# A change to a kernel

A Trainium2 kernel in raw Bass for eight cores. Each change is traced through the code before it is run; then its result is given, and at the end why.

## The inputs

From the reference program:

~~~python
kernel_name = 'mk_macaron_d1_jaxref_1024_c74e7c'
~~~

The reference program's inputs, by name, type and shape, before any split over the cores:

~~~text
L0_attn_x: float32 [8, 4096, 1024]
L0_attn_w: float32 [1024]
L0_attn_u: float32 [1024]
L0_attn_mix_k: float32 [1024]
L0_attn_mix_v: float32 [1024]
L0_attn_mix_r: float32 [1024]
L0_attn_Wk: float32 [1024, 1024]
L0_attn_Wv: float32 [1024, 1024]
L0_attn_Wr: float32 [1024, 1024]
L0_attn_Wo: float32 [1024, 1024]
L0_ffn_w_gate: float32 [4096, 1024]
L0_ffn_w_up: float32 [4096, 1024]
L0_ffn_w_down: float32 [1024, 4096]
~~~

## The kernel

This version passes the check below. Parts that the changes do not touch are left out, as marked.

~~~python
import contextlib
import numpy as np
import concourse.bass as bass
import concourse.mybir as mybir
from concourse.bass_utils import run_bass_kernel_spmd
F32 = mybir.dt.float32
BF16 = mybir.dt.bfloat16
F16 = mybir.dt.float16
F8 = mybir.dt.float8e4
ALU = mybir.AluOpType
ACT = mybir.ActivationFunctionType
AXX = mybir.AxisListType.X
P = 128
NEG = -1.0e30
RMAGIC = 12582912.0
HMAGIC = 1536.0
def _flat(t):
    return int(np.prod(t.shape[1:]))
def ap2(t, off, n, pcnt=P):
    return bass.AP(t, off, [[_flat(t), pcnt], [1, n]])
def ap3(t, off, d1, s1, d2, s2=1, pcnt=P):
    return bass.AP(t, off, [[_flat(t), pcnt], [s1, d1], [s2, d2]])
class Sig:
    def __init__(self, nc, ctx, name, table):
        self.sem = ctx.enter_context(nc.semaphore(name))
        self.n = 0
        self.whole = name in table
        self.at = table.setdefault(name, {})
    def tick(self, key=None, by=1):
        self.n += by
        if key is not None:
            self.at[key] = self.n
        return self.sem
    def val(self, key):
        return self.at[key] if self.whole else self.at.get(key, 1)
def build_pass(table, T, C, II):
    NCT = C // P
    TT = 512
    NSUB = TT // P
    NT = T // TT
    IW = 512
    NIW = II // IW
    NIC = II // P
    NST = NIW * NSUB
    ND = 8
    NJ = NIC // ND
    NW = 11
    NW0 = 5
    NFIRST = 3
    UB = 4096
    XW = TT + 16
    KD = 4
    NSLOT = NCT + 2
    SUM_BANK = (0, 1, 6)
    SLOT_FIRST = {0: 0, 1: 2, 2: 5, 3: 8, 4: 11, 5: 14, 6: 17, 7: 20, 8: 23, 9: 26}
    SLOT_LATER = {4: 0, 5: 5, 6: 10, 7: 15, 8: 20, 9: 24}
    nc = bass.Bass("TRN2", target_bir_lowering=False, dynamic_dma_scratch_size=1024)
    x_in = nc.dram_tensor("x", [T, C], F32, kind="ExternalInput").ap()
    out = nc.dram_tensor("out", [T, C], F32, kind="ExternalOutput").ap()
    wf_in = nc.dram_tensor("Wffn", [24, P, UB], F32, kind="ExternalInput").ap()
    wa_in = nc.dram_tensor("Watt", [16, P, UB // 2], F32, kind="ExternalInput").ap()
    prm_d = nc.dram_tensor("prm", [P, 5 * NCT], F32, kind="ExternalInput").ap()
    scr_f = nc.dram_tensor("scr_f", [24, P, UB], F8, kind="Internal").ap()
    scr_a = nc.dram_tensor("scr_a", [16, P, UB // 2], BF16, kind="Internal").ap()
    scr_x1 = nc.dram_tensor("scr_x1", [T, C], F32, kind="Internal").ap()
    scr_x2 = nc.dram_tensor("scr_x2", [T, C], F32, kind="Internal").ap()
    ctx = contextlib.ExitStack()
    with ctx:
        def sbt(name, shape, dt=F32):
            return ctx.enter_context(nc.sbuf_tensor(name, shape, dt))
        def sig(name):
            return Sig(nc, ctx, name, table)
        dv = sig("dve_done")
        ac = sig("act_done")
        pe = sig("pe_done")
        po = sig("pool_done")
        prm_in = sig("params_landed")
# ... lines 78 to 80 left out
        at_st = [sig(f"attn_chunk_stored{i}") for i in range(2)]
        w_in = [sig(f"unit_landed{i}") for i in range(NW)]
        x_ld = sig("x_landed")
        x_st = sig("x_stored")
# ... lines 85 to 87 left out
        psA = ctx.enter_context(nc.psum_tensor("psA", [P, 8, 512], F32))
        def psum(bank, n, pcnt=P):
            return ap2(psA, bank * 512, n, pcnt)
        prm = sbt("prm_sb", [P, 5 * NCT])
        wneg = sbt("wneg", [P, NCT])
# ... lines 93 to 114 left out
        dsc = [sbt(f"dsc{f}", [P, NSUB]) for f in range(2)]
        hm = sbt("hm", [P, NSUB, NIW // 2 + 1])
        ha = sbt("ha", [P, NSUB])
        wkd = sbt("wkd", [P, 1])
        prepd = sbt("prepd", [P, 1])
        hs = sbt("hs", [P, NSUB])
        xs = sbt("xs", [P, NSUB, C])
        xqT = sbt("xqT", [P, NCT, TT], F16)
        sctx = contextlib.ExitStack()
        def sb0(name, shape, dt=F32):
            return sctx.enter_context(nc.sbuf_tensor(name, shape, dt))
        atf = [sb0(f"atf{i}", [P, UB // 2]) for i in range(2)]
        atb = [sb0(f"atb{i}", [P, UB // 2], BF16) for i in range(2)]
        sctx.close()
        sctx = contextlib.ExitStack()
        atw = sb0("atw", [P, UB])
        junk = sb0("junk", [P, UB], F16)
        sctx.close()
        kvr_sb = [sbt(nm, [P, NCT, TT], F16) for nm in ("k_sb", "v_sb", "sr_sb")]
        k_sb, v_sb, sr_sb = kvr_sb
        sctx = contextlib.ExitStack()
        ring = [sb0(f"ring{i}", [P, UB // 2], BF16) for i in range(NW0)]
        gate = [sb0(f"gate{i}", [P, IW]) for i in range(4)]
        lctx = contextlib.ExitStack()
        cen0 = [lctx.enter_context(nc.sbuf_tensor(f"cen0{i}", [P, C], F32)) for i in range(NSUB)]
        xq0 = [lctx.enter_context(nc.sbuf_tensor(f"xq0{i}", [P, C], F16)) for i in range(NSUB)]
        lctx.close()
        hbuf = sb0("hbuf", [P, NSUB, II], F16)
        wctx = contextlib.ExitStack()
        def sb1(name, shape, dt=F32):
            return wctx.enter_context(nc.sbuf_tensor(name, shape, dt))
        wch = [ap2(sb1(f"wch{i}", [P, UB]), 0, UB) for i in range(6)] + [ap2(atw, 0, UB), ap2(xs, 0, UB)]
        qf = sb1("qf", [P, UB], F16)
        q8 = [sb1(f"q8{i}", [P, UB], F8) for i in range(2)]
        wctx.close()
        ring += [sb0(f"ring{i}", [P, UB // 2], BF16) for i in range(NW0, NW)]
        ring8 = [r.bitcast(F8) for r in ring]
        hqT = sb0("hqT", [P, NIC, TT], F16)
        xnT = sb0("xnT", [P, NCT, XW], BF16)
        lrp = [sb0(f"lrp{i}", [P, NCT, TT], BF16) for i in range(2)]
        rwk = lrp[1]
        wctx = contextlib.ExitStack()
        ob = sb1("ob", [P, TT + 1])
        pb = sb1("pb", [P, TT + 1])
        qb = sb1("qb", [P, TT + 1])
        bv = sb1("bv", [P, TT])
        eb = [sb1(f"eb{i}", [P, 3, TT]) for i in range(2)]
        dn = [sb1(f"dn{i}", [P, TT]) for i in range(2)]
        nm = [sb1(f"nm{i}", [P, TT]) for i in range(2)]
        wctx.close()
        wctx = contextlib.ExitStack()
        cen = [sb1(f"cen{i}", [P, C]) for i in range(NSUB)]
        xq = [sb1(f"xq{i}", [P, C], F16) for i in range(NSUB)]
        xn = [sb1(f"xn{i}", [P, C], BF16) for i in range(NSUB)]
        wctx.close()
        sctx.close()
        units = []
        for r in range(NT + 1):
            if r < NT:
                units += [("gu0", r, k) for k in range(2 * NIW)]
            if r >= 1:
                units += [("wo", r - 1, k) for k in range(4)]
            if r < NT:
                units += [("dn0", r, k) for k in range(ND)]
            if r >= 1:
                units += [("gu1", r - 1, k) for k in range(2 * NIW)]
            if r < NT:
                units += [("kvr", r, k) for k in range(12)]
            if r >= 1:
                units += [("dn1", r - 1, k) for k in range(ND)]
        unit_no = {u: n for n, u in enumerate(units)}
        N0 = 2 * NIW
        def slot(n):
            return n % NW0 if n < N0 else (5, 6, 7, 8, 9, 10, 1, 2, 3, 4, 0)[(n - N0) % NW]
        def before(n):
            if n < N0:
                return n - NW0
            return N0 - NW0 + n - N0 - (NW - NW0) if n < N0 + NW else n - NW
        def unit_src(ph, k):
            if ph in ("gu0", "gu1"):
                return scr_f[(k % 2) * 8 + k // 2, :, :]
            if ph in ("dn0", "dn1"):
                return scr_f[16 + k, :, :]
            if ph == "kvr":
                return scr_a[k, :, :]
            return scr_a[12 + k, :, :]
        def x_rows(t, i):
            return bass.AP(t.tensor, i * TT * C, [[C, P], [P * C, NSUB], [1, C]])
        def sync_prog(e):
            e.dma_start(prm[:], prm_d[:, :]).then_inc(prm_in.tick("all", 16), 16)
            e.dma_start(xs[:], x_rows(x_in, 0)).then_inc(x_ld.tick(("lnx", 0), 16), 16)
            def chunk(m):
                e.dma_start(wch[m % 8], wf_in[m, :, :]).then_inc(ch_in[m % 8].tick(m, 16), 16)
            def ternary_store(m):
                e.wait_ge(dv.sem, dv.val(("tern", m)))
                e.dma_start(scr_f[m, :, :], q8[m % 2][:]).then_inc(q8_st[m % 2].tick(m, 16), 16)
            def turn_xq(f, t, src=xq):
                for sub in range(NSUB):
                    e.wait_ge(dv.sem, dv.val(("xq", f, t, sub)))
                    e.dma_start_transpose(ap3(xqT, sub * P, NCT, TT, P), src[sub][:]
                                          ).then_inc(xqT_in[sub].tick((f, t), 16), 16)
            def turn_xn(t):
                for sub in range(NSUB):
                    e.wait_ge(dv.sem, dv.val(("xn", t, sub)))
                    e.dma_start_transpose(ap3(xnT, 16 + sub * P, NCT, XW, P), xn[sub][:]
                                          ).then_inc(xnT_in[sub].tick(t, 16), 16)
            def turn_hq(f, t, sub):
                e.wait_ge(dv.sem, dv.val(("hq", f, t, sub)))
                e.dma_start_transpose(ap3(hqT, sub * P, NIC, TT, P), ap2(hbuf, sub * II, II)
                                      ).then_inc(hqT_in[sub].tick((f, t), 16), 16)
            def after(ph, t, k):
                if ph in ("gu0", "gu1"):
                    f = int(ph == "gu1")
                    if k == 2 * NIW - 3:
                        turn_hq(f, t, 0)
                    if k == 2 * NIW - 2:
                        turn_hq(f, t, 1)
                    if k == 2 * NIW - 1:
                        turn_hq(f, t, 2)
                        turn_hq(f, t, 3)
                if ph == "dn0" and t >= 1 and k == 4:
                    turn_xq(1, t - 1)
                if ph == "wo" and t == NT - 1 and k == 3:
                    turn_xq(1, t)
                if ph == "gu0" and t == 0 and k == 15:
                    e.dma_start(xs[:], x_rows(x_in, 0)).then_inc(x_ld.tick(("d1", 0), 16), 16)
                if ph == "dn0" and t == 0 and k == ND - 1:
                    turn_xn(0)
                if ph == "gu1" and t + 1 < NT and k == 3:
                    turn_xn(t + 1)
                if ph == "kvr" and t + 1 < NT and k == 11:
                    turn_xq(0, t + 1)
                if ph == "gu0" and k == 1 and t >= 2:
                    e.wait_ge(dv.sem, dv.val(("dev", 1, t - 2, NSUB - 1)))
                    e.dma_start(x_rows(out, t - 2), xs[:]).then_inc(x_st.tick(("out", t - 2), 16), 16)
                if ph == "gu0" and k == 6 and t >= 1:
                    if t >= 2:
                        e.wait_ge(x_st.sem, x_st.val(("out", t - 2)))
                    else:
                        e.wait_ge(dv.sem, dv.val(("xread", 0, t)))
                    e.dma_start(xs[:], x_rows(scr_x1, t - 1)).then_inc(x_ld.tick(("wo", t - 1), 16), 16)
                if ph == "dn0" and k == 1 and t >= 1:
                    e.wait_ge(dv.sem, dv.val(("x2", t - 1, NSUB - 1)))
                    e.dma_start(x_rows(scr_x2, t - 1), xs[:]).then_inc(x_st.tick(("x2", t - 1), 16), 16)
                if ph == "dn0" and k == 5 and t >= 1:
                    e.wait_ge(dv.sem, dv.val(("xread", 1, t - 1)))
                    e.wait_ge(x_st.sem, x_st.val(("x2", t - 1)))
                    e.dma_start(xs[:], x_rows(x_in, t)).then_inc(x_ld.tick(("d1", t), 16), 16)
                r = t + 1 if ph == "gu1" else t
                if r < NT and ((ph == "gu1" and k == 1) or (ph == "kvr" and r == 0 and k == 0)):
                    e.wait_ge(dv.sem, dv.val(("dev", 0, r, NSUB - 1)))
                    e.dma_start(x_rows(scr_x1, r), xs[:]).then_inc(x_st.tick(("x1", r), 16), 16)
                if r + 1 < NT and ((ph == "gu1" and k == 10) or (ph == "kvr" and r == 0 and k == 3)):
                    e.wait_ge(dv.sem, dv.val(("xn", r, NSUB - 1)))
                    e.wait_ge(x_st.sem, x_st.val(("x1", r)))
                    e.dma_start(xs[:], x_rows(x_in, r + 1)).then_inc(x_ld.tick(("lnx", r + 1), 16), 16)
                if ph == "dn1" and t < NT - 1 and k == 1:
                    if t + 2 < NT:
                        e.wait_ge(dv.sem, dv.val(("xread", 0, t + 2)))
                    else:
                        e.wait_ge(dv.sem, dv.val(("xn", t + 1, NSUB - 1)))
                        e.wait_ge(x_st.sem, x_st.val(("x1", t + 1)))
                    e.wait_ge(x_st.sem, x_st.val(("x2", t)))
                    e.dma_start(xs[:], x_rows(scr_x2, t)).then_inc(x_ld.tick(("d2", t), 16), 16)
                if ph == "dn1" and t == NT - 2 and k == ND - 1:
                    e.wait_ge(dv.sem, dv.val(("dev", 1, t, NSUB - 1)))
                    e.dma_start(x_rows(out, t), xs[:]).then_inc(x_st.tick(("out", t), 16), 16)
                    e.wait_ge(x_st.sem, x_st.val(("out", t)))
                    e.dma_start(xs[:], x_rows(scr_x1, t + 1)).then_inc(x_ld.tick(("wo", t + 1), 16), 16)
            used_up = [0]
            def unit_load(n):
                ph, t, k = units[n]
                if before(n) >= 0:
                    e.wait_ge(pe.sem, pe.val(("unit", before(n))))
                    while used_up[0] <= before(n):
                        used_up[0] += 1
                        after(*units[used_up[0] - 1])
                if t == 0 and ph in ("gu0", "dn0"):
                    m = (k % 2) * 8 + k // 2 if ph == "gu0" else 16 + k
                    e.wait_ge(q8_st[m % 2].sem, q8_st[m % 2].val(m))
                if ph in ("kvr", "wo") and t == 0:
                    a = k + (12 if ph == "wo" else 0)
                    e.wait_ge(at_st[a % 2].sem, at_st[a % 2].val(a))
                dst = ring[slot(n)] if ph in ("kvr", "wo") else ring8[slot(n)]
                e.dma_start(dst[:], unit_src(ph, k)).then_inc(w_in[slot(n)].tick(n, 16), 16)
            for m in range(7):
                chunk(m)
            e.wait_ge(dv.sem, dv.val(("xread", 0, 0)))
            chunk(7)
            for m in range(16):
                if m < 8:
                    e.wait_ge(dv.sem, dv.val(("t1", m)))
                    chunk(m + 8)
                ternary_store(m)
                if m == 0:
                    turn_xq(0, 0, xq0)
                if 9 <= m <= 11:
                    unit_load(2 * (m - 9))
                    if m < 11:
                        unit_load(2 * (m - 9) + 1)
            for n in range(NW0, N0):
                unit_load(n)
                if n >= 11:
                    ternary_store(n + 5)
            for m in range(21, 24):
                ternary_store(m)
            e.wait_ge(dv.sem, dv.val("prep"))
            for n in range(N0, len(units)):
                unit_load(n)
            for n in range(len(units) - NW, len(units)):
                e.wait_ge(pe.sem, pe.val(("unit", n)))
                after(*units[n])
            e.wait_ge(dv.sem, dv.val(("dev", 1, NT - 1, NSUB - 1)))
            e.dma_start(x_rows(out, NT - 1), xs[:]).then_inc(x_st.tick(("out", NT - 1), 16), 16)
            e.wait_ge(x_st.sem, x_st.val(("out", NT - 1)))
        def gpsimd_prog(e):
            def own():
                e.wait_ge(po.sem, po.n)
            e.memset(mhalf[:], -0.5).then_inc(po.tick(), 1)
            def root(key):
                e.wait_ge(dv.sem, dv.val(("var", key)))
                var = ap3(mv, 1, NSUB, 2, 1)
                e.tensor_scalar(ve[:], var, 1.0e-5, None, ALU.add).then_inc(po.tick(), 1)
                own()
                e.tensor_tensor(ry[:], ve[:], mhalf[:], ALU.pow).then_inc(po.tick(), 1)
                own()
                e.tensor_tensor(rt[:], ry[:], ry[:], ALU.mult).then_inc(po.tick(), 1)
                own()
                e.tensor_tensor(rt[:], rt[:], ve[:], ALU.mult).then_inc(po.tick(), 1)
                own()
                e.tensor_scalar(rt[:], rt[:], -0.5, 1.5, ALU.mult, ALU.add).then_inc(po.tick(), 1)
                own()
                e.tensor_tensor(rstd[:], ry[:], rt[:], ALU.mult).then_inc(po.tick(("rstd", key)), 1)
            def cast(a):
                e.wait_ge(at_in[a % 2].sem, at_in[a % 2].val(a))
                if a >= 2:
                    e.wait_ge(at_st[a % 2].sem, at_st[a % 2].val(a - 2))
                e.tensor_copy(atb[a % 2][:], atf[a % 2][:]).then_inc(po.tick(("cast", a)), 1)
# ... lines 353 to 362 left out
        def scalar_prog(e):
            def own():
                e.wait_ge(ac.sem, ac.n)
            e.wait_ge(prm_in.sem, prm_in.val("all"))
            e.activation(wneg[:], ap2(prm, 0, NCT), ACT.Exp).then_inc(ac.tick("wexp"), 1)
            def abs_sum(m):
                e.wait_ge(ch_in[m % 8].sem, ch_in[m % 8].val(m))
                own()
                e.activation(junk[:], wch[m % 8], ACT.Abs, accum_out=red[:, m:m + 1]
                             ).then_inc(ac.tick(("abs", m)), 1)
            def scaled(m):
                if m % 8 == 0:
                    e.wait_ge(dv.sem, dv.val(("winv", m // 8)))
                if m % 2 and m < 16:
                    e.wait_ge(dv.sem, dv.val(("abs", m)))
                own()
                e.activation(wch[m % 8], wch[m % 8], ACT.Identity, bias=magic[:],
                             scale=winv[:, m // 8:m // 8 + 1]).then_inc(ac.tick(("scaled", m)), 1)
            for nb in range(0, 8, 2):
                abs_sum(nb)
            for m in range(8):
                scaled(m)
                if m in (2, 4, 6):
                    abs_sum(m + 6)
            abs_sum(14)
            def down_chunk(m):
                e.wait_ge(dv.sem, dv.val(("t1", m - 8)))
                e.dma_start(wch[m % 8], wf_in[m, :, :]).then_inc(ch_in[m % 8].tick(m, 16), 16)
            for m in range(8, 11):
                scaled(m)
            down_chunk(16)
            def prep_side(n):
                if n < 7:
                    down_chunk(17 + n)
                if n < 5:
                    scaled(11 + n)
                elif n < 19 and (n - 5) % 2 == 0:
                    abs_sum(16 + (n - 5) // 2)
                elif n == 18:
                    abs_sum(23)
                elif 20 <= n < 28:
                    scaled(16 + n - 20)
            def cast_load(a):
                if a >= 2:
                    e.wait_ge(po.sem, po.val(("cast", a - 2)))
                e.dma_start(atf[a % 2][:], wa_in[a, :, :]).then_inc(at_in[a % 2].tick(a, 16), 16)
            def cast_store(a):
                e.wait_ge(po.sem, po.val(("cast", a)))
                e.dma_start(scr_a[a, :, :], atb[a % 2][:]).then_inc(at_st[a % 2].tick(a, 16), 16)
            gate_free = [0] * 4
            def wkv_slot(t, i):
                if i < NCT:
                    b = i % 2
                    e.wait_ge(dv.sem, dv.val(("A", t, i)))
                    e.activation(ap2(eb[b], 0, 2 * TT), ap2(eb[b], 0, 2 * TT), ACT.Exp
                                 ).then_inc(ac.tick(), 1)
                if 1 <= i <= NCT:
                    b = (i - 1) % 2
                    e.wait_ge(dv.sem, dv.val(("B", t, i - 1)))
                    e.activation(dn[b][:], dn[b][:], ACT.Ln, bias=ones[:, 0:1]).then_inc(ac.tick(), 1)
                    own()
                    e.activation(dn[b][:], dn[b][:], ACT.Exp, scale=-1.0
                                 ).then_inc(ac.tick(("rec", t, i - 1)), 1)
                if i < NCT:
                    b = i % 2
                    e.activation(ap2(eb[b], 2 * TT, TT), ap2(eb[b], 2 * TT, TT), ACT.Sigmoid
                                 ).then_inc(ac.tick(("ex", t, i)), 1)
            def gu(f, t, side=None):
                for n in range(NST):
                    iw, sub = n // NSUB, n % NSUB
                    e.wait_ge(pe.sem, pe.val(("g", f, t, n)))
                    if gate_free[n % 4]:
                        e.wait_ge(dv.sem, gate_free[n % 4])
                    e.activation(gate[n % 4][:], psum(2 * (n % 4), IW), ACT.Silu,
                                 scale=gsc[f][:, sub:sub + 1]).then_inc(ac.tick(("gate", f, t, n)), 1)
                    gate_free[n % 4] = dv.val(("h", f, t, n))
                    if side is not None:
                        side(n)
            for r in range(NT + 1):
                s0 = KD if r >= 2 else 0
                starts = SLOT_LATER if r >= 2 else SLOT_FIRST
                def wkv_side(n):
                    for i in range(s0, NCT + 1):
                        if starts[i + 1] == n:
                            wkv_slot(r - 1, i)
                if r < NT:
                    gu(0, r, wkv_side if r >= 1 else prep_side)
                else:
                    for i in range(s0, NCT + 1):
                        wkv_slot(r - 1, i)
                if r >= 1:
                    gu(1, r - 1)
                if r == 0:
                    cast_load(0)
                    cast_load(1)
                    for a in range(16):
                        cast_store(a)
                        if a + 2 < 16:
                            cast_load(a + 2)
                    for i in range(2):
                        e.wait_ge(at_st[i].sem, at_st[i].val(14 + i))
                if r < NT:
                    for m in range(3):
                        for dch in range(NCT):
                            e.wait_ge(pe.sem, pe.val(("kvr", r, m, dch)))
                            e.activation(ap2(kvr_sb[m], dch * TT, TT), psum((m * NCT + dch) % 8, TT),
                                         ACT.Sigmoid if m == 2 else ACT.Copy
                                         ).then_inc(ac.tick(("kvr", r, m, dch)), 1)
                if 1 <= r < NT:
                    for i in range(KD):
                        wkv_slot(r, i)
        def vector_prog(e):
            def own():
                e.wait_ge(dv.sem, dv.n)
            e.memset(ones[:], 1.0).then_inc(dv.tick("ones"), 1)
            e.memset(magic[:], RMAGIC).then_inc(dv.tick(), 1)
            e.memset(stO[:], NEG).then_inc(dv.tick(), 1)
            e.memset(stP[:], 0.0).then_inc(dv.tick(), 1)
            e.memset(stQ[:], 0.0).then_inc(dv.tick(), 1)
            e.wait_ge(ac.sem, ac.val("wexp"))
            e.tensor_scalar(wneg[:], wneg[:], -1.0, None, ALU.mult).then_inc(dv.tick(), 1)
            def abs_sum(m):
                e.wait_ge(ch_in[m % 8].sem, ch_in[m % 8].val(m))
                e.tensor_reduce(red[:, m:m + 1], wch[m % 8], AXX, ALU.add,
                                apply_absolute_value=True).then_inc(dv.tick(("abs", m)), 1)
            def weight_mean(oi):
                e.wait_ge(ac.sem, ac.val(("abs", 8 * oi + (7 if oi == 2 else 6))))
                own()
                e.tensor_reduce(acc[:, oi:oi + 1], red[:, 8 * oi:8 * oi + 8], AXX, ALU.add
                                ).then_inc(dv.tick(("acc", oi)), 1)
                e.wait_ge(pe.sem, pe.val(("sum", oi)))
                e.tensor_scalar(wmean[:, oi:oi + 1], psum(SUM_BANK[oi], 1), 1.0 / (C * II), 1.0e-5,
                                ALU.mult, ALU.max).then_inc(dv.tick(("summed", oi)), 1)
                own()
                e.reciprocal(winv[:, oi:oi + 1], wmean[:, oi:oi + 1]).then_inc(dv.tick(("winv", oi)), 1)
                if oi < 2:
                    e.tensor_scalar(wk127[:, oi:oi + 1], wmean[:, oi:oi + 1], 1.0 / 127.0, None,
                                    ALU.mult).then_inc(dv.tick(), 1)
                else:
                    e.tensor_scalar(wkd[:], wmean[:, 2:3], 0.5, None, ALU.mult).then_inc(dv.tick(), 1)
            def ternary(m):
                b = m % 2
                own()
                e.wait_ge(ac.sem, ac.val(("scaled", m)))
                e.tensor_scalar(qf[:], wch[m % 8], RMAGIC, 1.0, ALU.subtract, ALU.min
                                ).then_inc(dv.tick(("t1", m)), 1)
                own()
                if m >= 2:
                    e.wait_ge(q8_st[b].sem, q8_st[b].val(m - 2))
                e.tensor_scalar(q8[b][:], qf[:], -1.0, None, ALU.max, saturate=False
                                ).then_inc(dv.tick(("tern", m)), 1)
            def prep_rest():
                for m in range(10, 16):
                    ternary(m)
                    yield
                for _ in range(12):
                    yield
                weight_mean(2)
                yield
                for m in range(16, 24):
                    ternary(m)
                    yield
                for i in range(2):
                    e.wait_ge(q8_st[i].sem, q8_st[i].val(22 + i))
                e.memset(prepd[:], 0.0).then_inc(dv.tick("prep"), 1)
            def stats(key):
                for sub in range(NSUB):
                    for j in range(2):
                        e.bn_stats(st6[:, sub, 6 * j:6 * j + 6], ap2(xs, sub * C + 512 * j, 512)
                                   ).then_inc(dv.tick(), 1)
                    yield
                own()
                for sub in range(NSUB):
                    e.bn_aggr(mv[:, sub, :], ap3(st6, sub * 12, 2, 6, 6)
                              ).then_inc(dv.tick(("var", key)), 1)
                yield
            def ln_quant(f, t, cen=cen, xq=xq):
                for _ in stats(("q", f, t)):
                    pass
                own()
                for sub in range(NSUB):
                    e.tensor_scalar(cen[sub][:], ap2(xs, sub * C, C), mv[:, sub, 0:1], None,
                                    ALU.subtract).then_inc(dv.tick(("xread", f, t)), 1)
                own()
                for sub in range(NSUB):
                    e.tensor_reduce(amax[:, sub:sub + 1], cen[sub][:], AXX, ALU.max,
                                    apply_absolute_value=True).then_inc(dv.tick(), 1)
                own()
                e.wait_ge(po.sem, po.val(("rstd", ("q", f, t))))
                e.tensor_tensor(amax[:], amax[:], rstd[:], ALU.mult).then_inc(dv.tick(), 1)
# ... lines 553 to 587 left out
            def ln_attn(t):
                r_now[0] = t
                own()
                if t:
                    e.tensor_copy(ap3(xnT, 15, NCT, XW, 1), ap3(xnT, 15 + TT, NCT, XW, 1)
                                  ).then_inc(dv.tick(), 1)
                else:
                    e.memset(ap3(xnT, 15, NCT, XW, 1), 0.0).then_inc(dv.tick(), 1)
                yield from stats(("n", t))
# ... lines 597 to 657 left out
            def wkv_C(t, ct):
                b = ct % 2
                own()
                e.wait_ge(ac.sem, ac.val(("rec", t, ct)))
                e.tensor_tensor(nm[b][:], nm[b][:], dn[b][:], ALU.mult).then_inc(dv.tick(), 1)
                own()
                e.tensor_tensor(ap2(rwk, ct * TT, TT), nm[b][:], ap2(sr_sb, ct * TT, TT), ALU.mult
                                ).then_inc(dv.tick(("rwk", t)), 1)
                yield
            def wkv_begin(t):
                e.wait_ge(ac.sem, ac.val(("kvr", t, 2, NCT - 1)))
                if t + 1 < NT:
                    for sub in range(NSUB):
                        e.wait_ge(xqT_in[sub].sem, xqT_in[sub].val((0, t + 1)))
                own()
            def wkv_slot(t, i):
                if i == 0:
                    wkv_begin(t)
                if i < NCT:
                    yield from wkv_A(t, i)
                if 1 <= i <= NCT:
                    yield from wkv_B(t, i - 1)
                if i >= 2:
                    yield from wkv_C(t, i - 2)
            def wkv(t, i0, i1):
                for i in range(i0, i1):
                    yield from wkv_slot(t, i)
            def wkv_paced(t, starts, pace):
                step = 0
                for i, at in starts.items():
                    while step < at:
                        yield
                        step += 1
                    k = 0
                    for _ in wkv_slot(t, i):
                        k += 1
                        if k % pace == 0:
                            yield
                            step += 1
# ... lines 697 to 712 left out
            def gu(f, t, bg, pace):
                for n in range(NST):
                    iw, sub = n // NSUB, n % NSUB
                    if iw == 0 and turned_before:
                        e.wait_ge(hqT_in[sub].sem, hqT_in[sub].val(turned_before[-1]))
                    e.wait_ge(pe.sem, pe.val(("u", f, t, n)))
                    e.wait_ge(ac.sem, ac.val(("gate", f, t, n)))
                    e.scalar_tensor_tensor(ap2(hbuf, sub * II + iw * IW, IW), psum(2 * (n % 4) + 1, IW),
                                           usc[f][:, sub:sub + 1], gate[n % 4][:], ALU.mult, ALU.mult
                                           ).then_inc(dv.tick(("h", f, t, n)), 1)
                    if iw % 2 and iw < NIW - 1:
                        own()
                        e.tensor_reduce(hm[:, sub, iw // 2:iw // 2 + 1],
                                        ap2(hbuf, sub * II + (iw - 1) * IW, 2 * IW), AXX, ALU.max,
                                        apply_absolute_value=True).then_inc(dv.tick(), 1)
                    if iw >= NIW - 2:
                        own()
                        c = NIW // 2 - 1 + iw - (NIW - 2)
                        e.tensor_reduce(hm[:, sub, c:c + 1], ap2(hbuf, sub * II + iw * IW, IW), AXX,
                                        ALU.max, apply_absolute_value=True).then_inc(dv.tick(), 1)
                    if iw == NIW - 1:
                        quant_h(f, t, sub)
                    for _ in range(pace):
                        next(bg, None)
                turned_before.append((f, t))
                for _ in bg:
                    pass
            turned_before = []
            def down_out(f, t):
                for sub in range(NSUB):
                    e.wait_ge(pe.sem, pe.val(("dn", f, t, sub)))
                    e.scalar_tensor_tensor(ap2(xs, sub * C, C), psum(2 * sub, C), dsc[f][:, sub:sub + 1],
                                           ap2(xs, sub * C, C), ALU.mult, ALU.add
                                           ).then_inc(dv.tick(("dev", f, t, sub)), 1)
            e.wait_ge(x_ld.sem, x_ld.val(("lnx", 0)))
            ln_quant(0, 0, cen0, xq0)
            for nb in range(1, 8, 2):
                abs_sum(nb)
            weight_mean(0)
            for m in range(8):
                ternary(m)
                if m in (3, 5, 7):
                    abs_sum(m + 6)
            abs_sum(15)
            weight_mean(1)
            own()
            e.tensor_scalar(gsc[0][:], amax[:], wk127[:, 0:1], None, ALU.mult).then_inc(dv.tick("gsc0"), 1)
            e.tensor_scalar(usc[0][:], amax[:], wk127[:, 1:2], None, ALU.mult).then_inc(dv.tick(), 1)
            for m in range(8, 10):
                ternary(m)
            for sub in range(NSUB):
                e.wait_ge(xqT_in[sub].sem, xqT_in[sub].val((0, 0)))
            for r in range(NT + 1):
                s0 = KD if r >= 2 else 0
                if r < NT:
                    gu(0, r, prep_rest() if r == 0 else wkv_paced(r - 1, SLOT_FIRST, 3) if r == 1
                       else wkv_paced(r - 1, SLOT_LATER, 2), 1)
                else:
                    for _ in wkv(r - 1, s0, NSLOT):
                        pass
                if r >= 1:
                    e.wait_ge(x_ld.sem, x_ld.val(("wo", r - 1)))
                    for sub in range(NSUB):
                        e.wait_ge(pe.sem, pe.val(("wo", r - 1, sub)))
                        e.tensor_tensor(ap2(xs, sub * C, C), psum(2 * sub, C), ap2(xs, sub * C, C), ALU.add
                                        ).then_inc(dv.tick(("x2", r - 1, sub)), 1)
# ... lines 779 to 784 left out
                if r >= 1:
                    gu(1, r - 1, ln_attn(r) if r < NT else iter(()), 3)
                elif r < NT:
                    for _ in ln_attn(r):
                        pass
                if r < NT:
                    e.wait_ge(pe.sem, pe.val(("kvr", r, 0, NCT - 1)))
                    for _ in lerp(2, lrp[0]):
                        pass
# ... lines 794 to 802 left out
        def tensor_prog(e):
            e.wait_ge(dv.sem, dv.val("ones"))
            def weight_sum(oi):
                e.wait_ge(dv.sem, dv.val(("acc", oi)))
                e.matmul(psum(SUM_BANK[oi], 1), ones[:], acc[:, oi:oi + 1], start=True, stop=True
                         ).then_inc(pe.tick(("sum", oi)), 1)
            weight_sum(0)
            weight_sum(1)
# ... lines 811 to 813 left out
            def bank(b):
                if dv_out[b]:
                    e.wait_ge(dv.sem, dv_out[b])
                if ac_out[b]:
                    e.wait_ge(ac.sem, ac_out[b])
                dv_out[b] = ac_out[b] = 0
                return b
            def landed(u):
                n = unit_no[u]
                e.wait_ge(w_in[slot(n)].sem, w_in[slot(n)].val(n))
                return slot(n)
            def used(u):
                pe.at[("unit", unit_no[u])] = pe.n
            def gu(f, t):
                ph = f"gu{f}"
                for iw in range(NIW):
                    for sub in range(NSUB):
                        n = iw * NSUB + sub
                        b = 2 * (n % 4)
                        if iw == 0:
                            e.wait_ge(xqT_in[sub].sem, xqT_in[sub].val((f, t)))
                        for j, nm_ in ((0, "g"), (1, "u")):
                            s = landed((ph, t, 2 * iw + j)) if sub == 0 else slot(unit_no[(ph, t, 2 * iw + j)])
                            bank(b + j)
                            for ct in range(NCT):
                                mm = e.matmul(psum(b + j, IW), ap2(xqT, ct * TT + sub * P, P),
                                              bass.AP(ring8[s], ct * IW, [[UB, P], [1, IW]]),
                                              start=(ct == 0), stop=(ct == NCT - 1))
                            mm.then_inc(pe.tick((nm_, f, t, n)), 1)
                            if sub == NSUB - 1:
                                used((ph, t, 2 * iw + j))
                        ac_out[b] = ac.val(("gate", f, t, n))
                        dv_out[b + 1] = dv.val(("h", f, t, n))
                        if f == 0 and t == 0 and n == 18:
                            bank(6)
                            weight_sum(2)
                            dv_out[6] = dv.val(("summed", 2))
            def down(f, t):
                ph = f"dn{f}"
                def block(k, sub):
                    s = slot(unit_no[(ph, t, k)])
                    for j in range(NJ):
                        for cw in range(2):
                            mm = e.matmul(psum(2 * sub + cw, 512),
                                          ap2(hqT, (k * NJ + j) * TT + sub * P, P),
                                          bass.AP(ring8[s], j * C + cw * 512, [[UB, P], [1, 512]]),
                                          start=(k == 0 and j == 0), stop=(k == ND - 1 and j == NJ - 1))
                    mm.then_inc(pe.tick(("dn", f, t, sub)), 1)
                    if sub == NSUB - 1:
                        used((ph, t, k))
                for sub in range(NSUB):
                    e.wait_ge(hqT_in[sub].sem, hqT_in[sub].val((f, t)))
                    bank(2 * sub)
                    bank(2 * sub + 1)
                    for k in range(NFIRST):
                        if sub == 0:
                            landed((ph, t, k))
                        block(k, sub)
                for k in range(NFIRST, ND):
                    landed((ph, t, k))
                    for sub in range(NSUB):
                        block(k, sub)
                for sub in range(NSUB):
                    dv_out[2 * sub] = dv_out[2 * sub + 1] = dv.val(("dev", f, t, sub))
            def kvr(t):
                for m in range(3):
                    e.wait_ge(dv.sem, dv.val(("lerp", m, t)))
                    for k in range(4):
                        s = landed(("kvr", t, m * 4 + k))
                        for j in range(2):
                            dch = k * 2 + j
                            b = bank((m * NCT + dch) % 8)
                            for ct in range(NCT):
                                mm = e.matmul(psum(b, TT), ap2(ring[s], (j * NCT + ct) * P, P),
                                              ap2(lrp[m % 2], ct * TT, TT),
                                              start=(ct == 0), stop=(ct == NCT - 1))
                            mm.then_inc(pe.tick(("kvr", t, m, dch)), 1)
                            ac_out[b] = ac.val(("kvr", t, m, dch))
                        used(("kvr", t, m * 4 + k))
            def wo(t):
                e.wait_ge(dv.sem, dv.val(("rwk", t)))
                for k in range(4):
                    s = landed(("wo", t, k))
                    for sub in range(NSUB):
# ... lines 898 to 900 left out
                        for j in range(2):
                            for cw in range(2):
                                mm = e.matmul(psum(2 * sub + cw, 512),
                                              ap2(rwk, (k * 2 + j) * TT + sub * P, P),
                                              ap2(ring[s], j * C + cw * 512, 512),
                                              start=(k == 0 and j == 0), stop=(k == 3 and j == 1))
                        mm.then_inc(pe.tick(("wo", t, sub)), 1)
                    used(("wo", t, k))
                for sub in range(NSUB):
# ... lines 910 to 923 left out
        with nc.Block() as block:
# ... lines 925 to 928 left out
            block.tensor(tensor_prog)
    return nc
def build_nc(T=4096, C=1024, II=4096):
    table = {}
    build_pass(table, T, C, II)
    return build_pass(table, T, C, II)
def kernel(L0_attn_x, L0_attn_w, L0_attn_u, L0_attn_mix_k, L0_attn_mix_v,
           L0_attn_mix_r, L0_attn_Wk, L0_attn_Wv, L0_attn_Wr, L0_attn_Wo,
           L0_ffn_w_gate, L0_ffn_w_up, L0_ffn_w_down):
    x = np.ascontiguousarray(np.asarray(L0_attn_x, dtype=np.float32))
    B, T, C = x.shape
    II = int(L0_ffn_w_gate.shape[0])
    def rows_units(w):
        w = np.asarray(w, np.float32).reshape(8, 512, 8, 128)
        return w.transpose(0, 3, 2, 1).reshape(8, 128, 4096)
    def cols_units(w, n):
        w = np.asarray(w, np.float32).reshape(C, n, -1, 128)
        return w.transpose(1, 3, 2, 0).reshape(n, 128, -1)
    def proj_units(w):
        w = np.asarray(w, np.float32).reshape(4, 2, 128, 8, 128)
        return w.transpose(0, 4, 1, 3, 2).reshape(4, 128, 2048)
    prm = np.stack([np.asarray(p, np.float32).reshape(C // 128, 128).T
                    for p in (L0_attn_w, L0_attn_u, L0_attn_mix_k, L0_attn_mix_v, L0_attn_mix_r)],
# ... lines 952 to 963 left out
    outp = np.stack([np.asarray(res.results[b]["out"], dtype=np.float32)
                     for b in range(B)], axis=0)
    return np.ascontiguousarray(outp)
~~~

## The check

Each version is built for the chip and then run in the instruction-level simulator with its race detector on. The run must end, and the outputs must be finite and agree with the reference within bounds. A version can fail by a data race, a semaphore race, a deadlock, NaN or inf, wrong values, a read of memory that it has not written, or a refusal by the build. The simulator fills memory that was never written with NaN and refuses most reads of bytes that still belong to an earlier tile.

## Change 1, to the kernel above

~~~diff
--- before.py
+++ after.py
@@ -183,9 +183,9 @@
             if r >= 1:
                 units += [("dn1", r - 1, k) for k in range(ND)]
         unit_no = {u: n for n, u in enumerate(units)}
-        N0 = 2 * NIW
+        N0 = 2 * NIW + ND
         def slot(n):
-            return n % NW0 if n < N0 else (5, 6, 7, 8, 9, 10, 1, 2, 3, 4, 0)[(n - N0) % NW]
+            return n % NW0 if n < N0 else (5, 6, 7, 8, 9, 10, 4, 0, 1, 2, 3)[(n - N0) % NW]
         def before(n):
             if n < N0:
                 return n - NW0
@@ -236,7 +236,8 @@
                     turn_xq(1, t - 1)
                 if ph == "wo" and t == NT - 1 and k == 3:
                     turn_xq(1, t)
-                if ph == "gu0" and t == 0 and k == 15:
+                if ph == "dn0" and t == 0 and k == 0:
+                    e.wait_ge(dv.sem, dv.val(("t1", 23)))
                     e.dma_start(xs[:], x_rows(x_in, 0)).then_inc(x_ld.tick(("d1", 0), 16), 16)
                 if ph == "dn0" and t == 0 and k == ND - 1:
                     turn_xn(0)
@@ -282,13 +283,15 @@
                     e.wait_ge(x_st.sem, x_st.val(("out", t)))
                     e.dma_start(xs[:], x_rows(scr_x1, t + 1)).then_inc(x_ld.tick(("wo", t + 1), 16), 16)
             used_up = [0]
+            def progress(n):
+                e.wait_ge(pe.sem, pe.val(("unit", n)))
+                while used_up[0] <= n:
+                    used_up[0] += 1
+                    after(*units[used_up[0] - 1])
             def unit_load(n):
                 ph, t, k = units[n]
                 if before(n) >= 0:
-                    e.wait_ge(pe.sem, pe.val(("unit", before(n))))
-                    while used_up[0] <= before(n):
-                        used_up[0] += 1
-                        after(*units[used_up[0] - 1])
+                    progress(before(n))
                 if t == 0 and ph in ("gu0", "dn0"):
                     m = (k % 2) * 8 + k // 2 if ph == "gu0" else 16 + k
                     e.wait_ge(q8_st[m % 2].sem, q8_st[m % 2].val(m))
@@ -312,12 +315,16 @@
                     unit_load(2 * (m - 9))
                     if m < 11:
                         unit_load(2 * (m - 9) + 1)
-            for n in range(NW0, N0):
+            for n in range(NW0, 2 * NIW):
                 unit_load(n)
-                if n >= 11:
-                    ternary_store(n + 5)
-            for m in range(21, 24):
-                ternary_store(m)
+            for k in range(ND):
+                ternary_store(16 + k)
+                if k == 1:
+                    unit_load(2 * NIW)
+                    unit_load(2 * NIW + 1)
+                    progress(2 * NIW - 1)
+                if k >= 2:
+                    unit_load(2 * NIW + k)
             e.wait_ge(dv.sem, dv.val("prep"))
             for n in range(N0, len(units)):
                 unit_load(n)
@@ -396,12 +403,14 @@
                     down_chunk(17 + n)
                 if n < 5:
                     scaled(11 + n)
-                elif n < 19 and (n - 5) % 2 == 0:
-                    abs_sum(16 + (n - 5) // 2)
-                elif n == 18:
-                    abs_sum(23)
-                elif 20 <= n < 28:
-                    scaled(16 + n - 20)
+                if n in (8, 10, 13, 15, 18, 20, 23, 25):
+                    abs_sum(16 + (8, 10, 13, 15, 18, 20, 23, 25).index(n))
+                if n == 27:
+                    scaled(16)
+                    scaled(17)
+                if n == NST - 1:
+                    for m in range(18, 24):
+                        scaled(m)
             def cast_load(a):
                 if a >= 2:
                     e.wait_ge(po.sem, po.val(("cast", a - 2)))
@@ -515,13 +524,16 @@
                 for m in range(10, 16):
                     ternary(m)
                     yield
-                for _ in range(12):
+                for _ in range(20):
                     yield
                 weight_mean(2)
                 yield
-                for m in range(16, 24):
+                ternary(16)
+                ternary(17)
+                for _ in range(5):
+                    yield
+                for m in range(18, 24):
                     ternary(m)
-                    yield
                 for i in range(2):
                     e.wait_ge(q8_st[i].sem, q8_st[i].val(22 + i))
                 e.memset(prepd[:], 0.0).then_inc(dv.tick("prep"), 1)
@@ -844,7 +856,7 @@
                                 used((ph, t, 2 * iw + j))
                         ac_out[b] = ac.val(("gate", f, t, n))
                         dv_out[b + 1] = dv.val(("h", f, t, n))
-                        if f == 0 and t == 0 and n == 18:
+                        if f == 0 and t == 0 and n == 26:
                             bank(6)
                             weight_sum(2)
                             dv_out[6] = dv.val(("summed", 2))
~~~

### Trace

1. Hunks in order.
 - `N0` goes from 16 to 24, with a new slot table; this touches `ring` and `before`.
 - The "d1" load of `xs` moves from `gu0` k=15 to `dn0` k=0, behind a wait on `("t1", 23)`.
 - `progress(n)` is split out of `unit_load`: it waits on `pe`, then runs the `after` actions.
 - The sync loop interleaves `ternary_store(16+k)` with loads of units 16..23, and calls `progress(15)` at k=1.
 - ACT `prep_side` moves the `abs_sum` of chunks 16..23 to n=8..25, `scaled(16)` and `scaled(17)` to n=27, and `scaled(18..23)` to n=31.
 - DVE `prep_rest` uses 20 idle yields, then `weight_mean(2)`, ternary 16 and 17, 5 yields, and 18..23.
 - PE `weight_sum(2)` moves from n=18 to n=26, in bank 6.

2. Slots. For n<24 the slot is n%5. For n=24..29 slots 5..10 are new. For n=30 the slot is 4 and `before` = 24-5+30-24-6 = 19, with 19%5=4. n=31..34 give slots 0,1,2,3 and before 20..23, with residues 0,1,2,3. From n=35, `before` is n-11 and the table has period 11. Every reuse waits for the unit that last held the slot, so this closes.

3. PE and DVE around the third weight sum. DVE's `next(bg)` number q runs after h(q-1). Calls 1..6 run ternary 10..15 (n=0..5), calls 7..26 idle (n=6..25), and call 27 (n=26) runs `weight_mean(2)`. It waits for ACT's `abs(23)`, issued at n=25. PE issues g and u of n=26 before `weight_sum(2)`, so h(26) can happen. n=26 uses banks 4 and 5. Bank 6 was last used by n=23, and `bank(6)` waits for gate 23. n=27 uses bank 6 and waits for "summed". `scaled(16)` follows gate 27. No cycle and no bank conflict here.

4. Does the sync queue deadlock? Stores 16 and 17 need ternary 16 and 17, run in call 28 (n=27), fed by `scaled(16)` and `scaled(17)` at n=27. At k=1 come units 16 and 17 (before 11 and 12), then `progress(15)`, which needs only PE's `gu(0,0)`. Ternary 18 needs store 16, and ternary 20 needs store 18, which comes at k=2. At k=5 store 21 goes out, then `unit_load(21)` waits for unit 16, whose `after` waits on t1(23). Ternary 22 needs store 20, made at k=4, so t1(23) is reachable. Units 16..18, which `down` needs first, are loaded by k=2. At k=7 store 23 releases "prep". The queue runs to its end.

5. What does `progress(15)` issue early? `after` for `gu0` k=13 runs `turn_hq(0,0,0)`, k=14 runs sub 1, and k=15 runs subs 2 and 3. Each waits only on `("hq", f, t, sub)` and DMAs into `ap3(hqT, sub * P, NIC, TT, P)`. Before the change, unit 13's `after` was reached by `unit_load(24)`, which stood after `e.wait_ge(dv.sem, dv.val("prep"))`. Now it runs at k=1, before chunks 18..23 are stored.

6. Whose bytes are under `hqT`? `wctx.close()` frees `wch0..5`, `qf` and `q8`; then `ring5..10`, `hqT`, `xnT` and `lrp` are allocated from the same start. In bytes per partition from that start:
 - `wch0` 0..16384, `wch1` ..32768, `wch2` ..49152, `wch3` ..65536.
 - `ring5..10` take 6·4096 = 24576.
 - `hqT` is 32·512·2 = 32768 bytes, so it covers 24576..57344.

 So `hqT` lies on the top half of `wch1`, all of `wch2` and the lower half of `wch3`. These hold chunks 17, 18 and 19. Each `turn_hq` writes 32 pieces, one every 1024 bytes over the whole of `hqT`.

7. Are chunks 18 and 19 finished by then? Chunk 17 is: sync waited on `("tern", 17)`. For 18, calls 28..32 (n=27..31) spend the five yields, and the sixth resumption comes from `for _ in bg: pass` after h(31) and `quant_h(0,0,3)`. So DVE's t1(18), reading `wch2`, is issued after all four "hq" ticks. ACT's `scaled(18)` and `scaled(19)`, which read and write `wch2` and `wch3` in place, sit in the n=31 side call after gate 31. They wait on winv and on `ac`, never on `hqT_in`. On the other side, `turn_hq` waits on "hq" and PE unit 15 only. Nothing orders the transposes with `scaled(18)`, `scaled(19)`, t1(18) or t1(19). The body of `quant_h` is partly left out, but a wait inside it for t1(18) could not be met, since t1(18) comes later on the same DVE queue.

8. Could ternary 18 wait long enough elsewhere? Its q8 wait is for store 16, issued before `progress(15)`. It adds an order with that store and none with the transposes. The conflict stands: a DMA writes `hqT` over bytes that ACT and DVE still use as `wch2` and `wch3`.

9. A second place: `wch6` is `atw`, 16384 bytes, allocated from the same start as `atf0` and `atf1`, 8192 each. After `gu(0,0)` ACT issues `cast_load(0)` and `cast_load(1)`, which for a<2 wait on nothing. Before the change, gate 31 waited for h(27), and ternary 22 had run at call 26, so t1(22) was past. Now `scaled(22)` is issued at n=31 just before, and t1(22) comes later on DVE. The loads overwrite `wch6` with no order against DVE's read. This is another race of the same kind.

10. The `xs` load behind t1(23) is sound: `wch7` is `xs`, chunk 23's last reader is t1(23), and the new wait closes it. Slots 0..4 carry `dn0`, and that ring lies before `hbuf`, outside the `wch` area. `xnT` and `ring5` onward are written after "prep" and are covered.

11. Weighing: the build and the semaphore chains look sound up to the `hqT` transposes. The unordered writes over chunks 18 and 19 (step 7) exist on every schedule, and the `atf` loads over chunk 22 (step 9) join them. Wrong weights would follow, but the race detector should report the overlap first. The forecast is a data race.

Verdict before the run: it fails with a data race (chance of passing: 4 in 100).

### Result

The version failed with a data race.

~~~text
RaceCondition: Single-core race (core 0)
WRITE(hqT) without proper synchronization with prior op WRITE(wch2) which is Activation instruction #76, but this WRITE is only synchronized with Activation instructions through #72. The current op is SDMA packets on HWDGE queue of SP (qSPDynamicHW) engines 0,1,2,3,4,5,6,7,8,9,10,11,12,13,14,15 (#58 on engine 0).
Prior Instruction I-2187 : ACT Activation out=[dt.float32@wch2_set:[[4096, 128], [1, 4096]]] in=[dt.float32@wch2_set:[[4096, 128], [1, 4096]], dt.float32@magic_set:[[1, 128], [1, 1]], dt.float32@winv_set+2:[[3, 128], [1, 1]], 0] func=ActivationFunctionType.Identity  update:S[act_done]++1
Current Instruction I-168 :  SP DmaTransposeAnt out=[dt.float16@hqT_set:[[16384, 128], [512, 32], [1, 128]]] in=[dt.float16@hbuf_set:[[16384, 128], [1, 4096]]] tile_src_rows=16 tile_src_cols=128  update:S[hqT_landed0]+=16
~~~

## Trying a fix

Step 7 of the trace found this fault. The current I-168 is the first `turn_hq`, writing `hqT`; the prior I-2187, Activation #76, is a `scaled` write of `wch2`, beyond the synchronized #72. Step 9's slip, `cast_load(0)` over `wch6`, is mended as well.

~~~diff
--- before.py
+++ after.py
@@ -323,4 +323,5 @@
                     unit_load(2 * NIW)
                     unit_load(2 * NIW + 1)
+                    e.wait_ge(dv.sem, dv.val(("t1", 19)))
                     progress(2 * NIW - 1)
                 if k >= 2:
@@ -463,4 +464,5 @@
                     gu(1, r - 1)
                 if r == 0:
+                    e.wait_ge(dv.sem, dv.val(("t1", 22)))
                     cast_load(0)
                     cast_load(1)
~~~

t1(19) follows `scaled(18)`, `scaled(19)` and t1(18), so all four transposes come after the last uses of `wch2` and `wch3`. It needs only store 16, already issued. t1(22) needs stores 18 and 19, at k=2 and k=3, which need no cast, so neither wait closes a cycle. Chunks 20 and 21 lie above `hqT`. Left-out lines, such as `quant_h`, remain the main risk. Chance of passing: 88 in 100.

The patched version passed the check.

The pass confirms the two waits together; no run tested the `cast_load(0)` wait alone, and the patched version was not run on a chip. The patch cures the overwrites by waiting for the last readers of the shared bytes. Each wait also holds what stands behind it on its queue: store 18, for one, now waits for t1(19) as well as for ternary 18. In the try, "It needs only store 16" is true of the stores of chunks 16 to 23 alone: t1(19) also comes after h(31), `scaled(18)`, `scaled(19)` and t1(18), none of which needs later work of the sync queue. It gives up the overlap of the `hqT` transposes with the last reads and writes of chunks 18 and 19. The forecast's risk rests on the left-out body of `quant_h`. The printed code shows no other place to mend.

## Why change 1 failed

Buffers allocated after `wctx.close()` reuse the staging bytes, as `atf0` and `atf1` share those of `atw`, and program order on one queue does not protect them from another. Before the change the "prep" wait stood ahead of every transpose into `hqT`, and gate 31 came after t1(22); the change removed both orders. A chip is exposed too: the Trainium skill's architecture page calls unsynced concurrent access to the same memory a real hazard.

The trace in hindsight. The forecast was right; steps 5 to 7 decided it.

Step 4's "needs only PE's `gu(0,0)`" leaves out the "hq" waits inside that `progress` call, which step 5 supplies. Step 7 has a false detail: "They wait on winv and on `ac`". `scaled` waits for winv only when `m % 8 == 0`, so 18 and 19 wait directly on `ac` alone; the winv order comes through `scaled(16)`. The conclusion stands.

Step 7 also calls the body of `quant_h` "partly left out", but none of it is printed, only the call. Step 9's second race was not reported by any run, though the printed waits support it. The patched version closes it with the t1(22) wait.

To carry over. When DMA transposes are moved ahead of a wait that retired staging buffers, add up the byte range of the destination and check that the remaining waits cover the last reader and writer of every staging buffer under it.
